# A change to a kernel

A Trainium2 kernel in raw Bass. Each change is traced through the code before it is run; then its result is given, and at the end why.

## The inputs

From the reference program:

~~~python
kernel_name = 'mk_decoder_postln_d2_seqx_r4_5a7e97'
~~~

The reference program's inputs, by name, type and shape:

~~~text
x: float32 [8, 256, 256]
ctx_1024: float32 [8, 256, 256]
L0_attn_in_proj: float32 [256, 64]
L0_attn_out_proj: float32 [64, 256]
L0_attn_frequencies: float32 [64]
L0_attn_decays: float32 [64]
L0_attn_ss_W: float32 [256, 256]
L0_attn_ss_b: float32 [256]
L0_attn_gate_W: float32 [256, 256]
L0_attn_gate_b: float32 [256]
L0_attn_fin_W: float32 [256, 256]
L0_attn_fin_b: float32 [256]
L0_xattn_Wq: float32 [256, 256]
L0_xattn_Wk: float32 [256, 256]
L0_xattn_Wv: float32 [256, 256]
L0_xattn_Wo: float32 [256, 256]
L0_ffn_w_up: float32 [8, 1024, 256]
L0_ffn_w_down: float32 [8, 256, 1024]
L0_ffn_b_up: float32 [8, 1024]
L0_ffn_b_down: float32 [8, 256]
L0_ffn_w_router: float32 [8, 256]
L1_attn_w_qkv: float32 [256, 768]
L1_xattn_Wq: float32 [256, 256]
L1_xattn_bq: float32 [256]
L1_xattn_Wk: float32 [256, 256]
L1_xattn_bk: float32 [256]
L1_xattn_Wv: float32 [256, 256]
L1_xattn_bv: float32 [256]
L1_xattn_Wo: float32 [256, 256]
L1_xattn_bo: float32 [256]
L1_ffn_rw1: float32 [256, 256]
L1_ffn_rb1: float32 [256]
L1_ffn_rw2: float32 [256, 8]
L1_ffn_rb2: float32 [8]
L1_ffn_we1: float32 [8, 256, 1024]
L1_ffn_be1: float32 [8, 1024]
L1_ffn_we2: float32 [8, 1024, 256]
L1_ffn_be2: float32 [8, 256]
~~~

## The kernel

This version passes the check below. Parts that the changes do not touch are left out, as marked.

~~~python
from contextlib import ExitStack
import numpy as np
import concourse.bass as bass
from concourse import mybir
F32 = mybir.dt.float32
BF16 = mybir.dt.bfloat16
I32 = mybir.dt.int32
U32 = mybir.dt.uint32
ALU = mybir.AluOpType
ACT = mybir.ActivationFunctionType
AX = mybir.AxisListType
P = 128
B, S, D = 8, 256, 256
N = B * S
NT = N // P
QT = S // P
KC = D // P
NH, DK = 16, 16
HP = NH // 2
STATES = 64
FFT = 2 * S
NF = FFT // P
E, U, TOPK = 8, 1024, 2
# ... lines 24 to 28 left out
STEP = 16
class Core:
# ... lines 31 to 41 left out
    def ps(self, name, shape=(P, 512), dtype=F32):
        return self.stack.enter_context(self.nc.psum_tensor(name, list(shape), dtype))
# ... lines 44 to 46 left out
def fold(ap, n):
    return ap.rearrange("p (n c) -> p n c", n=n)
def spread(ap, n, axis):
    shape = list(ap.shape)
    shape.insert(axis, n)
    return ap.unsqueeze(axis).broadcast_to(shape)
# ... lines 53 to 58 left out
def wait_reuse(engine, sem, value):
    if not (isinstance(value, int) and value <= 0):
        engine.wait_ge(sem, value)
def each_batch(engine, body, last=(B - 1) * STEP):
# ... lines 63 to 65 left out
class Norm:
    def __init__(self, core, tag):
# ... lines 68 to 72 left out
        self.summed = core.sem(f"{tag}_summed")
# ... lines 74 to 79 left out
    def vector_moments(self, nc, dve, i):
        dve.wait_ge(self.summed, i + STEP)
        for qt in range(QT):
# ... lines 83 to 86 left out
        for qt in range(QT):
# ... lines 88 to 98 left out
        for qt in range(QT):
# ... lines 100 to 103 left out
def kernel_spectrum(nc, a, g, mx, load_rest):
    with ExitStack() as stack:
        core = Core(nc, stack)
# ... lines 107 to 122 left out
        k_ps = core.ps("k_ps")
# ... lines 124 to 132 left out
        with nc.Block() as block:
# ... lines 134 to 145 left out
            def _(act):
                act.wait_ge(loaded, 5 * 16)
                nc.scalar.activation(mode[:, 2:3], mode[:, 0:1], ACT.Exp).then_inc(decayed, 1)
# ... lines 149 to 159 left out
            def _(dve):
# ... lines 161 to 188 left out
                nc.vector.tensor_tensor(modes[:, :], wave[:, :], decay_env[:, :], ALU.mult).then_inc(v, 1)
# ... lines 190 to 226 left out
def mixer_phase(nc, a, g, mx):
    with ExitStack() as stack:
        core = Core(nc, stack)
        xb = core.sb("m_xb", [P, QT, D])
        xT = core.sb("m_xT", [P, KC, S])
# ... lines 232 to 238 left out
        norm = Norm(core, "m")
        ps_xT, ps_re, ps_im, ps_gate, ps_y, ps_ss, ps_out = (core.ps(f"m_ps{n}") for n in range(7))
        xb_ready, xT_ps, xT_ready, u_ps, prod_ready, yf_ready = (
            core.sem(f"m_{n}") for n in ("xb_ready", "xT_ps", "xT_ready", "u_ps", "prod_ready", "yf_ready"))
# ... lines 243 to 245 left out
        last_base = (B - 1) * STEP
        with nc.Block() as block:
            @block.gpsimd
            def _(pool):
                def take(j):
                    wait_reuse(pool, u_ps, j)
                    nc.gpsimd.tensor_copy(xb[:, :, :].rearrange("p t c -> p (t c)"), batch_of(g.x_all, j))\
                        .then_inc(xb_ready, STEP)
# ... lines 254 to 260 left out
                def back(i):
                    wait_reuse(pool, norm.summed, i)
                    nc.gpsimd.tensor_tensor(xr[:, :, :], fold(batch_of(g.x_all, i), QT),
                                            spread(mx.fin_b[:, :], QT, 1), ALU.add).then_inc(xr_ready, STEP)
# ... lines 265 to 282 left out
            def _(pe):
                def front(j):
                    pe.wait_ge(xb_ready, j + STEP)
                    wait_reuse(pe, xT_ready, j)
# ... lines 287 to 290 left out
                    last.then_inc(xT_ps, STEP)
# ... lines 292 to 298 left out
                def gate(j):
                    pe.wait_ge(xT_ready, j + STEP)
# ... lines 301 to 307 left out
                def inverse(i):
# ... lines 309 to 324 left out
                def project(i):
                    pe.wait_ge(mix_ready, i + STEP)
                    wait_reuse(pe, norm.summed, i)
# ... lines 328 to 335 left out
                def batch(i):
                    inverse(i)
# ... lines 338 to 340 left out
                    project(i)
                each_batch(pe, batch, last_base - STEP)
                inverse(last_base)
                state(last_base)
                project(last_base)
            @block.scalar
            def _(act):
                def take(j):
                    act.wait_ge(xT_ps, j + STEP)
                    wait_reuse(act, gate_ps, j)
                    nc.scalar.activation(xT[:, :, :], fold(ps_xT[:, :], KC), ACT.Copy).then_inc(xT_ready, STEP)
# ... lines 352 to 358 left out
                def back(i):
                    act.wait_ge(y_ps, i + STEP)
                    wait_reuse(act, ss_ps, i)
                    nc.scalar.activation(yT[:, :, :], fold(ps_y[:, :], KC), ACT.Copy).then_inc(yT_ready, STEP)
# ... lines 363 to 376 left out
                each_batch(act, batch, last_base - STEP)
                back(last_base)
                state(last_base)
            @block.vector
            def _(dve):
                def spectrum(j):
                    dve.wait_ge(u_ps, j + STEP)
                    wait_reuse(dve, yf_ready, j)
                    nc.vector.tensor_tensor(prod[:, 0, :], ps_re[:, :], mx.spec_re[:, :], ALU.mult)
                    nc.vector.tensor_tensor(prod[:, 1, :], ps_im[:, :], mx.spec_im[:, :], ALU.mult)
                    nc.vector.tensor_tensor(prod[:, 2, :], ps_re[:, :], mx.spec_im[:, :], ALU.mult)
                    nc.vector.tensor_tensor(prod[:, 3, :], ps_im[:, :], mx.spec_re2[:, :], ALU.mult)\
                        .then_inc(prod_ready, STEP)
                def back(i):
                    dve.wait_ge(out_ps, i + STEP)
                    dve.wait_ge(xr_ready, i + STEP)
                    wait_reuse(dve, norm.done, i)
                    nc.vector.tensor_tensor(norm.y[:, :, :], fold(ps_out[:, :], QT), xr[:, :, :], ALU.add)\
                        .then_inc(norm.summed, STEP)
                    norm.vector_moments(nc, dve, i)
                    norm.vector_scale(nc, dve, i, g.x_all)
# ... lines 398 to 401 left out
                each_batch(dve, batch, last_base - STEP)
                back(last_base)
def attention_phase(nc, a, g, tag, w, *, cross, causal, top, project, scale,
                    loads=()):
    UNITS = QT * HP
    HALF = UNITS // KC
    PAIRS = HP // KC
# ... lines 409 to 414 stand in the diff
    def keys(qt):
        return qt + 1 if causal else QT
    with ExitStack() as stack:
        core = Core(nc, stack)
        xb = core.sb(f"{tag}_xb", [P, QT, D])
        xT = core.sb(f"{tag}_xT", [P, KC, S])
        cT = core.sb(f"{tag}_cT", [P, KC, S]) if cross else xT
        qT = core.sb(f"{tag}_qT", [P, KC, S])
        kz = core.sb(f"{tag}_kz", [P, KC, 2 if top else NH // KC, S])
        val = core.sb(f"{tag}_val", [P, QT, HP * 4 * DK])
        prob = core.sb(f"{tag}_prob", [P, PROBS, 2, S])
        if top:
            turned_weights = core.sb(f"{tag}_probT", [P, TURNED, 2, QT, P])
        else:
            group_weights = [core.sb(f"{tag}_probT{qt}", [P, GROUP, 2, keys(qt), P]) for qt in range(QT)]
        sums = core.sb(f"{tag}_sums", [P, PROBS, 2])
        inverse = core.sb(f"{tag}_inverse", [P, PROBS, 2])
        neg_max = core.sb(f"{tag}_neg_max", [P, 4, 2])
        ctxT = core.sb(f"{tag}_ctxT", [P, KC, S])
        if top:
            top8 = core.sb(f"{tag}_top8", [P, 2, 2, KEPT // 8, 8])
            top_exp = core.sb(f"{tag}_top_exp", [P, 2, KEPT])
            scores = core.sb(f"{tag}_scores", [P, 2, 2, S])
            rest = core.sb(f"{tag}_rest", [P, 2, 2, 2, S])
            kept = core.sb(f"{tag}_kept", [P, 2, 2, S])
            bk = core.sb(f"{tag}_bk_masked", [P, KC, 2])
        bq = core.sb(f"{tag}_bq_scaled", [P, KC]) if w.bq is not None else None
# ... lines 442 to 455 stand in the diff
        last_base = (B - 1) * STEP
        def probT(u):
            if top:
# ... lines 459 to 469 stand in the diff
                def load(j):
                    wait_reuse(sp, v_ps, j)
                    b_rows = KC * P // STEP
                    src = a["ctxT"][bass.ds(j * b_rows, KC * P), :]
                    sp.dma_start(cT[:, :, :], src.rearrange("(k p) s -> p k s", p=P)).then_inc(cT_loaded, 16)
                for load_more in loads:
                    load_more(sp)
# ... lines 477 to 479 left out
            def _(pool):
                def take(j):
                    wait_reuse(pool, xT_ps, j)
                    nc.gpsimd.tensor_copy(xb[:, :, :].rearrange("p t c -> p (t c)"), batch_of(g.x_all, j))\
                        .then_inc(xb_ready, STEP)
                def residual(i):
                    wait_reuse(pool, norm.done, i)
                    if w.bo is None:
                        nc.gpsimd.tensor_copy(norm.y[:, :, :].rearrange("p t c -> p (t c)"),
                                              batch_of(g.x_all, i)).then_inc(xr_ready, STEP)
                    else:
                        nc.gpsimd.tensor_tensor(norm.y[:, :, :], fold(batch_of(g.x_all, i), QT),
# ... lines 492 to 501 stand in the diff
                        n = S
                    else:
                        n = keys(unit(u)[1]) * P
                    pool.wait_ge(inverse_ready, i + u + 1)
                    nc.gpsimd.tensor_tensor(slot[:, :, 0:n], slot[:, :, 0:n],
                                            spread(inverse[:, u % PROBS, :], n, 2), ALU.mult)\
                        .then_inc(p_ready, 1)
# ... lines 509 to 574 stand in the diff
                        last = nc.tensor.matmul(out[:, :, qt * P:(qt + 1) * P], g.ident16[:, :],
                                                g.causal16[:, :, :], start=False, stop=True)
                    last.then_inc(s_ps, 1)
                def turn(i, u):
                    n_keys = keys(unit(u)[1])
                    pe.wait_ge(p_ready, i + u + 1)
                    wait_reuse(pe, pt_ready, i + u - 1)
                    for h in range(2):
                        for kt in range(n_keys):
                            c = (h * QT + kt) * P
                            last = nc.tensor.transpose(t_bank[u % 2][:, c:c + P],
                                                       prob[:, u % PROBS, h, kt * P:(kt + 1) * P], g.ident[:, :])
                    last.then_inc(tp_ps, 1)
                def gather(i, u):
                    m, qt, j = unit(u)
# ... lines 590 to 656 stand in the diff
                    act.wait_ge(w.loaded, w.loads)
                    nc.scalar.mul(bq[:, :], w.bq[:, :], scale).then_inc(bq_ready, 1)
                    act.wait_ge(bq_ready, 1)
                if top:
                    act.wait_ge(bk_ready, 1)
                act.wait_ge(val_zeroed, 1)
                def take_x(j):
                    act.wait_ge(xT_ps, j + STEP)
                    wait_reuse(act, v_ps, j)
# ... lines 666 to 672 stand in the diff
                    else:
                        last = nc.scalar.activation(qT[:, m, :], j_bank[m][:, 0:S], ACT.Identity,
                                                    bias=bq[:, m:m + 1], scale=scale)
                    last.then_inc(q_ready, HALF)
                    if top:
                        for h in range(2):
# ... lines 679 to 684 stand in the diff
                    for t in range(QT):
# ... lines 686 to 709 stand in the diff
                    wait_reuse(act, subtracted, i + u - 1)
                    wait_reuse(act, tp_ps, i + u - 1)
                    nc.scalar.mul(neg_max[:, u % 4, :], top8[:, u % 2, :, 0, 0], -1.0).then_inc(neg_ready, 1)
                    act.wait_ge(neg_ready, i + u + 1)
                    for h in range(2):
                        last = nc.scalar.activation(kept[:, u % 2, h, :], scores[:, u % 2, h, :], ACT.Exp,
                                                    bias=neg_max[:, u % 4, h:h + 1])
                    last.then_inc(kept_ready, 1)
                    for h in range(2):
                        nc.scalar.activation(top_exp[:, h, :], top8[:, u % 2, h, :, :].rearrange("p r c -> p (r c)"),
                                             ACT.Exp, bias=neg_max[:, u % 4, h:h + 1],
                                             accum_out=sums[:, u % PROBS, h:h + 1])
                    for h in range(2):
                        last = nc.scalar.activation(prob[:, u % 2, h, :], rest[:, u % 2, 1, h, :], ACT.Exp,
                                                    bias=neg_max[:, u % 4, h:h + 1])
                    last.then_inc(dropped_ready, 1)
                def turned(i, u):
                    act.wait_ge(tp_ps, i + u + 1)
                    wait_reuse(act, av_ps, i + u + 1 - TURNED)
                    nc.scalar.activation(probT(u).rearrange("p h k c -> p (h k c)"),
# ... lines 730 to 766 stand in the diff
                    turned(last_base, UNITS - 1)
# ... lines 768 to 778 stand in the diff
                    for t in range(QT):
# ... lines 780 to 796 stand in the diff
                    wait_reuse(dve, av_ps, i + GROUP * ((u - TURNED) // GROUP + 1))
                    src = t_bank[u % 2][:, :].rearrange("p (h k c) -> p h k c", h=2, k=QT)
                    nc.vector.tensor_copy(probT(u), src[:, :, 0:n_keys, :])\
                        .then_inc(pt_ready, 1)
                def select(i, u):
                    dve.wait_ge(s_read, i + u + 1)
                    wait_reuse(dve, dropped_ready, i + u - 1)
# ... lines 804 to 807 left out
                    for r in range(rounds):
                        src = [scores[:, u % 2, h, :] if r == 0 else rest[:, u % 2, (r - 1) % 2, h, :]
                               for h in range(2)]
                        for h in range(2):
# ... lines 812 to 814 left out
                            nc.vector.max(top8[:, u % 2, h, r, :], src[h]).then_inc(top_step, 1)
                        for h in range(2):
                            dve.wait_ge(top_step, base + 4 * r + 1 + h)
                            dve.sem_inc(carrier, 1)
                            last = nc.vector.match_replace(rest[:, u % 2, r % 2, h, :],
                                                           top8[:, u % 2, h, r, :], src[h], NEG)
                            last.then_inc(*((top_step, 1) if (r, h) != (rounds - 1, 1) else (topk_ready, 1)))
                def add(i):
                    dve.wait_ge(o_ps, i + STEP)
                    dve.wait_ge(xr_ready, i + STEP)
                    nc.vector.tensor_tensor(norm.y[:, :, :], fold(j_bank[0][:, :], QT), norm.y[:, :, :], ALU.add)\
                        .then_inc(norm.summed, STEP)
                dve.wait_ge(w.loaded, w.loads)
                if top:
                    for m in range(KC):
# ... lines 830 to 865 stand in the diff
def route_phase(nc, a, g, tag, w, r, xs):
    with ExitStack() as stack:
        core = Core(nc, stack)
        xb = core.sb(f"{tag}_xb", [P, QT, D])
        xT = core.sb(f"{tag}_xT", [P, KC, S])
        hid = core.sb(f"{tag}_hid", [P, KC, S]) if w.rw1 is not None else xT
# ... lines 872 to 886 left out
        xT_bank, hid_bank, logit_bank, sum_bank = (core.ps(f"{tag}_b{n}") for n in range(4))
        xb_ready, xT_ps, xT_ready, hid_ps, hid_ready, logit_ps, logit_ready = (
            core.sem(f"{tag}_{n}") for n in ("xb_ready", "xT_ps", "xT_ready", "hid_ps", "hid_ready", "logit_ps",
# ... lines 890 to 896 left out
        with nc.Block() as block:
# ... lines 898 to 912 left out
            def _(pool):
                def batch(i):
                    wait_reuse(pool, xT_ps, i)
                    nc.gpsimd.tensor_copy(xb[:, :, :].rearrange("p t c -> p (t c)"), batch_of(g.x_all, i))\
                        .then_inc(xb_ready, STEP)
# ... lines 918 to 936 left out
            def _(pe):
                pe.wait_ge(w.loaded, w.loads)
                def batch(i):
                    pe.wait_ge(xb_ready, i + STEP)
                    wait_reuse(pe, xT_ready, i)
                    for k in range(KC):
                        for t in range(QT):
                            last = nc.tensor.transpose(xT_bank[:, k * S + t * P:k * S + (t + 1) * P],
                                                       xb[:, t, k * P:(k + 1) * P], g.ident[:, :])
                    last.then_inc(xT_ps, STEP)
                    pe.wait_ge(xT_ready, i + STEP)
# ... lines 948 to 968 left out
            def _(act):
                def batch(i):
                    act.wait_ge(xT_ps, i + STEP)
                    wait_reuse(act, logit_ps, i)
                    nc.scalar.activation(xT[:, :, :], fold(xT_bank[:, :], KC), ACT.Copy).then_inc(xT_ready, STEP)
# ... lines 974 to 981 left out
                nc.scalar.activation(gap[:, 1, :], gap[:, 0, :], ACT.Exp).then_inc(exp_ready, 1)
            @block.vector
            def _(dve):
# ... lines 985 to 989 left out
                def batch(i):
# ... lines 991 to 993 left out
                    src = fold(logit_bank[:, 0:QT * E], QT)
                    if w.rb2 is None:
                        nc.vector.tensor_copy(out, src).then_inc(logit_ready, STEP)
# ... lines 997 to 1000 left out
                dve.wait_ge(logit_ready, B * STEP)
# ... lines 1002 to 1035 left out
                src, other, reach = 3, 4, 1
                while reach < E:
# ... lines 1038 to 1040 left out
                    src, other, reach = other, (5 if other == 4 else 4), 2 * reach
# ... lines 1042 to 1068 left out
def expert_phase(nc, a, g, tag, r, xs, ys, func):
    with ExitStack() as stack:
        core = Core(nc, stack)
# ... lines 1072 to 1085 left out
        with nc.Block() as block:
# ... lines 1087 to 1099 left out
            def _(pe):
# ... lines 1101 to 1119 left out
                def turn(j):
                    for c in range(CH):
                        pe.wait_ge(hid_ready, j * CH + c + 1)
                        if c == 0:
                            wait_reuse(pe, hidT_ready, j * CH)
                        for n in range(UC // CH):
                            last = nc.tensor.transpose(t_bank[c][:, n * P:(n + 1) * P],
                                                       hid[:, c * 512 + n * P:c * 512 + (n + 1) * P], g.ident[:, :])
                        last.then_inc(hidT_ps, 1)
# ... lines 1129 to 1156 left out
            def _(act):
# ... lines 1158 to 1164 left out
                def result(j):
                    act.wait_ge(down_ps, j + 1)
                    wait_reuse(act, y_stored, j * 16)
                    nc.scalar.activation(y[:, :], y_bank[:, 0:D], ACT.Copy).then_inc(y_ready, 1)
# ... lines 1169 to 1175 left out
            def _(dve):
                def take(j):
                    dve.wait_ge(xgT_ps, j + 1)
                    wait_reuse(dve, up_ps, j * CH)
                    nc.vector.tensor_copy(xgT[:, :, :], fold(x_bank[:, 0:KC * P], KC)).then_inc(xgT_ready, 1)
                def turned(j):
                    for c in range(CH):
                        dve.wait_ge(hidT_ps, j * CH + c + 1)
                        if c == 0:
                            wait_reuse(dve, down_ps, j)
                        half = UC // CH
                        nc.vector.tensor_copy(hidT[:, c * half:(c + 1) * half, :], fold(t_bank[c][:, :], half))\
                            .then_inc(hidT_ready, 1)
# ... lines 1189 to 1196 left out
def combine_phase(nc, a, g, tag, r, ys, twice, out, extra):
    with ExitStack() as stack:
        core = Core(nc, stack)
        rows = core.sb(f"{tag}_rows", [P, 2, TOPK, QT, D])
        index = core.sb(f"{tag}_index", [P, 2, TOPK, QT], U32)
        part = core.sb(f"{tag}_part", [P, 2, QT, D])
        norm = Norm(core, tag)
# ... lines 1204 to 1210 left out
        with nc.Block() as block:
            @block.gpsimd
            def _(pool):
                def gather(j, s):
                    for k in range(TOPK):
                        col = j // (STEP // QT) + k * NT
                        last = nc.gpsimd.tensor_copy(index[:, s, k, :], r.slots[:, bass.ds(col, QT)])
                    last.then_inc(index_ready, STEP)
                    pool.wait_ge(index_ready, j + STEP)
                    pool.sem_inc(carrier, 1)
                    for k in range(TOPK):
                        for qt in range(QT):
                            pool.indirect_dma_start(
                                out=rows[:, s, k, qt, :], out_offset=None, in_=ys[:, :],
                                in_offset=bass.IndirectOffsetOnAxis(ap=index[:, s, k, qt:qt + 1], axis=0))\
                                .then_inc(gathered[s], 16)
# ... lines 1227 to 1235 left out
            def _(dve):
                def pair(p):
                    for s in range(2):
# ... lines 1239 to 1241 left out
                        wait_reuse(dve, norm.done, i)
# ... lines 1243 to 1258 left out
                        last.then_inc(norm.summed, STEP)
# ... lines 1260 to 1265 left out
            def _(sp):
                if extra is not None:
                    extra(sp)
                if out is not None:
                    def batch(i):
                        sp.wait_ge(norm.done, i + STEP)
                        sp.dma_start(out[bass.ds(i * (S // STEP), S), :]
                                     .rearrange("(t p) c -> p t c", p=P),
                                     fold(batch_of(g.x_all, i), QT)).then_inc(stored, 16)
                    each_batch(sp, batch)
                    sp.wait_ge(stored, B * 16)
class Weights:
    wq = wk = wv = wo = bq = bk = bv = bo = rw1 = rb1 = rb2 = router = None
    def __init__(self, core, a, tag, mats=(), cols=(), rows=(), narrow=()):
# ... lines 1280 to 1336 left out
        self.ident = core.sb("ident", [P, P])
# ... lines 1338 to 1342 left out
        self.head_mask = core.sb("head_mask", [P, NH // KC])
        self.iota = core.sb("iota", [P, ROUTED])
        self.minus_half = core.sb("minus_half", [P, QT])
        self.minus_one = core.sb("minus_one", [P, 2])
# ... lines 1347 to 1384 left out
def decoder(nc, a, out):
    xs = [nc.dram_tensor(f"xs{n}", (ROUTED * P, D), F32) for n in range(2)]
    ys = [nc.dram_tensor(f"ys{n}", (ROUTED * P, D), F32) for n in range(2)]
    with ExitStack() as stack:
        core = Core(nc, stack)
        g = Shared(nc, core, a)
        with ExitStack() as first:
            w0 = Weights(Core(nc, first), a, "c0", mats=(("wq", "L0_wqT"), ("wk", "L0_wkT"),
                                                         ("wv", "L0_wvT"), ("wo", "L0_woT")))
            with ExitStack() as early:
                mx = Mixer(Core(nc, early))
                def load_first(sp):
# ... lines 1397 to 1399 left out
                    for n in range(2):
                        sp.dma_start(xs[n].rearrange("(t p) c -> p t c", p=P),
                                     spread(g.zeros[:, :], ROUTED, 1)).then_inc(g.zeroed, 16)
# ... lines 1403 to 1405 left out
            attention_phase(nc, a, g, "c0", w0, cross=True, causal=True, top=False, project=True,
                            scale=DK ** -0.5)
        experts(nc, a, g, 0, xs[0], ys[0], out)
        with ExitStack() as second:
# ... lines 1410 to 1412 left out
            attention_phase(nc, a, g, "s1", ws, cross=False, causal=False, top=False, project=False,
                            scale=D ** -0.5, loads=(ws.load, prefetch))
        with ExitStack() as third:
# ... lines 1416 to 1418 left out
            attention_phase(nc, a, g, "c1", wc, cross=True, causal=False, top=True,
                            project=True, scale=DK ** -0.5, loads=(wc.load,))
# ... lines 1421 to 1423 left out
        core = Core(nc, stack)
# ... lines 1425 to 1436 left out
def _laid_out(i):
# ... lines 1438 to 1442 left out
    turn = 2 * np.pi * np.outer(t, f) / FFT
# ... lines 1444 to 1497 left out
~~~

## The check

Each version is built for the chip and then run in the instruction-level simulator with its race detector on. The run must end, and the outputs must be finite and agree with the reference within bounds. A version can fail by a data race, a semaphore race, a deadlock, NaN or inf, wrong values, a read of memory that it has not written, or a refusal by the build. The simulator fills memory that was never written with NaN and refuses most reads of bytes that still belong to an earlier tile.

## Change 1, to the kernel above

~~~diff
--- before.py
+++ after.py
@@ -409,6 +409,8 @@
     GROUP = 1 if top else PAIRS
     PROBS = 2 if top else 4
     TURNED = 2 * GROUP
+    LAG = 1 if top else 2
+    AHEAD = 2 if top else 3
     def unit(u):
         u %= UNITS
         return u // HALF, u // PAIRS % QT, u % PAIRS
@@ -442,14 +444,14 @@
         carrier = core.sem(f"{tag}_carrier")
         bq_ready = core.sem(f"{tag}_bq_ready")
         norm = Norm(core, tag)
-        s_bank = [core.ps(f"{tag}_s{n}") for n in range(2)]
+        s_banks = [core.ps(f"{tag}_s{n}") for n in range(AHEAD)]
         t_bank = [core.ps(f"{tag}_t{n}") for n in range(2)]
-        o_bank = [core.ps(f"{tag}_o{n}") for n in range(KC)]
+        o_banks = [core.ps(f"{tag}_o{n}") for n in range(5 - AHEAD - 1)]
         j_bank = [core.ps(f"{tag}_j{n}") for n in range(2)]
-        names = ("xb_ready cT_loaded xT_ps xT_ready q_ready k_ps k_ready v_ps v_ready s_ps s_read "
+        names = ("xb_ready cT_loaded xT_ps xT_ready q_ready qk_ps k_ready v_ps v_ready s_ps s_read "
                  "max_ready topk_ready top_step neg_ready kept_ready dropped_ready subtracted inverse_ready p_ready tp_ps "
                  "pt_ready av_ps ctx_ready o_ps xr_ready val_zeroed bk_ready").split()
-        (xb_ready, cT_loaded, xT_ps, xT_ready, q_ready, k_ps, k_ready, v_ps, v_ready, s_ps, s_read,
+        (xb_ready, cT_loaded, xT_ps, xT_ready, q_ready, qk_ps, k_ready, v_ps, v_ready, s_ps, s_read,
          max_ready, topk_ready, top_step, neg_ready, kept_ready, dropped_ready, subtracted, inverse_ready, p_ready, tp_ps,
          pt_ready, av_ps, ctx_ready, o_ps, xr_ready, val_zeroed, bk_ready) = (
             core.sem(f"{tag}_{n}") for n in names)
@@ -459,11 +461,17 @@
                 return turned_weights[:, u % TURNED, :, :, :]
             _, qt, j = unit(u)
             return group_weights[qt][:, j, :, :, :]
+        def s_bank(n, u):
+            return s_banks[(UNITS * n + u) % AHEAD]
+        def o_bank(m):
+            return o_banks[m][:, 0:S] if len(o_banks) == KC else o_banks[0][:, m * S:(m + 1) * S]
         def batches(engine, body):
-            body(0, True, False)
-            with engine.Fori(STEP, last_base - STEP + 1, STEP) as i:
-                body(i, False, False)
-            body(last_base, False, True)
+            body(0, 0, True, False)
+            assert (B - 2) % AHEAD == 0
+            with engine.Fori(STEP, last_base - AHEAD * STEP + 1, AHEAD * STEP) as i:
+                for n in range(AHEAD):
+                    body(i + n * STEP if n else i, (n + 1) % AHEAD, False, False)
+            body(last_base, (B - 1) % AHEAD, False, True)
         with nc.Block() as block:
             @block.sync
             def _(sp):
@@ -492,10 +500,10 @@
                                                 spread(w.bo[:, :], QT, 1), ALU.add).then_inc(xr_ready, STEP)
                 def weights(i, u):
                     slot = prob[:, u % PROBS, :, :]
-                    pool.wait_ge(dropped_ready if top else s_read, i + u + 1)
-                    nc.gpsimd.tensor_tensor(inverse[:, u % PROBS, :], sums[:, u % PROBS, :],
-                                            g.minus_one[:, :], ALU.pow).then_inc(inverse_ready, 1)
                     if top:
+                        pool.wait_ge(dropped_ready, i + u + 1)
+                        nc.gpsimd.tensor_tensor(inverse[:, u % PROBS, :], sums[:, u % PROBS, :],
+                                                g.minus_one[:, :], ALU.pow).then_inc(inverse_ready, 1)
                         nc.gpsimd.tensor_tensor(slot, kept[:, u % 2, :, :], slot, ALU.subtract)\
                             .then_inc(subtracted, 1)
                         pool.wait_ge(subtracted, i + u + 1)
@@ -509,66 +517,68 @@
                 nc.gpsimd.memset(val[:, :, :], 0.0).then_inc(val_zeroed, 1)
                 pool.wait_ge(w.loaded, w.loads)
                 take(0)
-                def body(i, first, last):
+                def body(i, n, first, last):
                     for u in range(UNITS):
                         weights(i, u)
-                        if u == 1 and not first:
-                            residual(i - STEP)
                         if u == 3 and not last:
                             take(i + STEP)
-                        if u == 7 and not first:
+                        if u == 8 and not first:
                             norm.pool_rstd(nc, pool, i - STEP, g.minus_half)
+                        if u == 12:
+                            residual(i)
                 batches(pool, body)
-                residual(last_base)
                 norm.pool_rstd(nc, pool, last_base, g.minus_half)
             @block.tensor
             def _(pe):
                 def turn_x(j):
                     pe.wait_ge(xb_ready, j + STEP)
-                    wait_reuse(pe, q_ready, j)
-                    wait_reuse(pe, k_ready, j)
+                    wait_reuse(pe, v_ready, j)
                     for k in range(KC):
                         for t in range(QT):
                             last = nc.tensor.transpose(j_bank[1][:, k * S + t * P:k * S + (t + 1) * P],
                                                        xb[:, t, k * P:(k + 1) * P], g.ident[:, :])
                     last.then_inc(xT_ps, STEP)
-                def project_qk(j, m):
+                def project_q(j, m):
                     if m == 0:
                         pe.wait_ge(xT_ready, j + STEP)
                         if cross:
                             pe.wait_ge(cT_loaded, j + STEP)
-                    wait_reuse(pe, v_ready, j + HALF * m)
+                        wait_reuse(pe, norm.summed, j - STEP)
+                    else:
+                        pe.wait_ge(v_ready, j + HALF)
                     for k in range(KC):
-                        last = nc.tensor.matmul(j_bank[m][:, 0:S], w.wq[:, k * D + m * P:k * D + (m + 1) * P],
-                                                xT[:, k, :], start=k == 0, stop=k == KC - 1)
+                        nc.tensor.matmul(j_bank[m][:, 0:S], w.wq[:, k * D + m * P:k * D + (m + 1) * P],
+                                         xT[:, k, :], start=k == 0, stop=k == KC - 1)
+                def project_k(j, m):
                     for k in range(KC):
                         last = nc.tensor.matmul(j_bank[m][:, S:2 * S], w.wk[:, k * D + m * P:k * D + (m + 1) * P],
                                                 cT[:, k, :], start=k == 0, stop=k == KC - 1)
-                    last.then_inc(k_ps, HALF)
-                def project_v(j, m):
-                    if m == 1:
-                        wait_reuse(pe, norm.summed, j)
-                    for t in range(QT):
-                        for k in range(KC):
-                            last = nc.tensor.matmul(j_bank[1 - m][:, t * P:(t + 1) * P],
-                                                    cT[:, k, t * P:(t + 1) * P],
-                                                    w.wv[:, k * D + m * P:k * D + (m + 1) * P],
-                                                    start=k == 0, stop=k == KC - 1)
-                    last.then_inc(v_ps, HALF)
-                def score(i, u):
+                    last.then_inc(qk_ps, HALF)
+                def project_v(j, m, t):
+                    if m == 1 and t == 0:
+                        pe.wait_ge(q_ready, j + STEP)
+                        pe.wait_ge(k_ready, j + STEP)
+                    for k in range(KC):
+                        last = nc.tensor.matmul(j_bank[1][:, t * P:(t + 1) * P], cT[:, k, t * P:(t + 1) * P],
+                                                w.wv[:, k * D + m * P:k * D + (m + 1) * P],
+                                                start=k == 0, stop=k == KC - 1)
+                    if t == QT - 1:
+                        last.then_inc(v_ps, HALF)
+                def score(i, n, u):
                     m, qt, j = unit(u)
                     if u % HALF == 0:
                         pe.wait_ge(q_ready, i + u + HALF)
-                        pe.wait_ge(k_ready, i + u + HALF)
-                    wait_reuse(pe, s_read, i + u - 1)
-                    n = keys(qt) * P
-                    out = fold(s_bank[u % 2][:, :], 2)[:, :, 0:n]
+                    if qt == 0 and (not top or j == 0):
+                        pe.wait_ge(k_ready, i + u // HALF * HALF + (HALF if top else 2 * j + 2))
+                    wait_reuse(pe, s_read, i + u + 1 - AHEAD)
+                    seen = keys(qt) * P
+                    out = fold(s_bank(n, u)[:, :], 2)[:, :, 0:seen]
                     if top:
                         rows = slice(32 * j, 32 * j + 32)
-                        moving = kz[rows, m, :, 0:n]
+                        moving = kz[rows, m, :, 0:seen]
                     else:
                         rows = slice(0, P)
-                        moving = kz[:, m, 2 * j:2 * j + 2, 0:n]
+                        moving = kz[:, m, 2 * j:2 * j + 2, 0:seen]
                     last = nc.tensor.matmul(out, qT[rows, m, qt * P:(qt + 1) * P], moving,
                                             start=True, stop=not causal)
                     if causal:
@@ -590,67 +600,71 @@
                     pe.wait_ge(pt_ready, i + u + 1)
                     if (u + 1) % HALF == GROUP % HALF:
                         pe.wait_ge(v_ready, i + (u // HALF + 1) * HALF)
-                        wait_reuse(pe, ctx_ready, i + (u // HALF - 1) * HALF)
+                        wait_reuse(pe, ctx_ready, i + (u // HALF + 1 - len(o_banks)) * HALF)
                     steps = [(h, kt) for h in range(2) for kt in range(keys(qt))]
                     for h, kt in steps:
                         for member in range(u - GROUP + 1, u + 1):
                             pair = unit(member)[2]
                             at = ((m * PAIRS + pair) * 2 + h) * 2 * DK
                             last = nc.tensor.matmul(
-                                o_bank[m][32 * pair:32 * pair + 32, qt * P:(qt + 1) * P],
+                                o_bank(m)[32 * pair:32 * pair + 32, qt * P:(qt + 1) * P],
                                 val[:, kt, at:at + 2 * DK], probT(member)[:, h, kt, :],
                                 start=(h, kt) == steps[0], stop=(h, kt) == steps[-1])
                     last.then_inc(av_ps, GROUP)
-                def tail(i, ahead=True):
-                    pe.wait_ge(ctx_ready, i + STEP)
-                    if ahead:
-                        pe.wait_ge(q_ready, i + STEP + HALF)
-                        pe.wait_ge(k_ready, i + STEP + HALF)
-                    else:
-                        pe.wait_ge(v_ready, i + STEP)
-                    for qt in range(QT):
-                        for k in range(KC):
-                            piece = ctxT[:, k, qt * P:(qt + 1) * P]
-                            if project:
-                                last = nc.tensor.matmul(j_bank[0][:, qt * D:(qt + 1) * D], piece,
-                                                        w.wo[:, k * D:(k + 1) * D], start=k == 0, stop=k == KC - 1)
-                            else:
-                                last = nc.tensor.transpose(j_bank[0][:, qt * D + k * P:qt * D + (k + 1) * P],
-                                                           piece, g.ident[:, :])
-                    last.then_inc(o_ps, STEP)
+                def tail(i, qt):
+                    if qt == 0:
+                        pe.wait_ge(ctx_ready, i + STEP)
+                    for k in range(KC):
+                        piece = ctxT[:, k, qt * P:(qt + 1) * P]
+                        if project:
+                            last = nc.tensor.matmul(j_bank[0][:, qt * D:(qt + 1) * D], piece,
+                                                    w.wo[:, k * D:(k + 1) * D], start=k == 0, stop=k == KC - 1)
+                        else:
+                            last = nc.tensor.transpose(j_bank[0][:, qt * D + k * P:qt * D + (k + 1) * P],
+                                                       piece, g.ident[:, :])
+                    if qt == QT - 1:
+                        last.then_inc(o_ps, STEP)
+                def behind(i, first, u):
+                    if u >= LAG or not first:
+                        turn(i, u - LAG)
+                    if (u - LAG) % GROUP == 0 and (u > LAG or not first):
+                        gather(i, u - LAG - 1)
                 pe.wait_ge(w.loaded, w.loads)
                 pe.wait_ge(val_zeroed, 1)
                 turn_x(0)
-                project_qk(0, 0)
-                project_v(0, 0)
-                score(0, 0)
-                score(0, 1)
-                def body(i, first, last):
+                project_q(0, 0)
+                project_k(0, 0)
+                project_v(0, 0, 0)
+                project_v(0, 0, 1)
+                for u in range(AHEAD):
+                    score(0, 0, u)
+                def body(i, n, first, last):
                     for u in range(UNITS):
-                        if u + 2 < UNITS or not last:
-                            score(i, u + 2)
+                        if u + AHEAD < UNITS or not last:
+                            score(i, n, u + AHEAD)
                         if u == 1:
-                            project_qk(i, 1)
-                        if u == 3 and not first:
-                            tail(i - STEP)
-                        if u == 5:
-                            project_v(i, 1)
-                        if u == 8 and not last:
+                            project_q(i, 1)
+                        if u == 2:
+                            project_k(i, 1)
+                        if u in (4, 5) and not first:
+                            tail(i - STEP, u - 4)
+                        if u in (7, 8):
+                            project_v(i, 1, u - 7)
+                        if u == 9 and not last:
                             turn_x(i + STEP)
                         if u == 10 and not last:
-                            project_qk(i + STEP, 0)
-                        if u == 12 and not last:
-                            project_v(i + STEP, 0)
-                        if u >= 1 or not first:
-                            turn(i, u - 1)
-                        if (u - 1) % GROUP == 0 and (u >= 2 or not first):
-                            gather(i, u - 2)
+                            project_q(i + STEP, 0)
+                        if u == 11 and not last:
+                            project_k(i + STEP, 0)
+                        if u in (12, 13) and not last:
+                            project_v(i + STEP, 0, u - 12)
+                        behind(i, first, u)
                 batches(pe, body)
-                turn(last_base, UNITS - 1)
-                if GROUP == 1:
-                    gather(last_base, UNITS - 2)
+                for u in range(UNITS, UNITS + LAG):
+                    behind(last_base, False, u)
                 gather(last_base, UNITS - 1)
-                tail(last_base, ahead=False)
+                for qt in range(QT):
+                    tail(last_base, qt)
             @block.scalar
             def _(act):
                 if w.bq is not None:
@@ -666,7 +680,7 @@
                     nc.scalar.activation(xT[:, :, :], fold(j_bank[1][:, :], KC), ACT.Copy)\
                         .then_inc(xT_ready, STEP)
                 def queries(j, m):
-                    act.wait_ge(k_ps, j + (m + 1) * HALF)
+                    act.wait_ge(qk_ps, j + (m + 1) * HALF)
                     wait_reuse(act, s_ps, j + (m - 1) * HALF)
                     if w.bq is None:
                         last = nc.scalar.activation(qT[:, m, :], j_bank[m][:, 0:S], ACT.Copy, scale=scale)
@@ -679,6 +693,13 @@
                             last = nc.scalar.activation(kz[:, m, h, :], j_bank[m][:, S:2 * S], ACT.Identity,
                                                         bias=bk[:, m, h:h + 1], scale=g.pair_mask[:, h:h + 1])
                         last.then_inc(k_ready, HALF)
+                def key_rows(j, m, pair):
+                    if pair == 0:
+                        act.wait_ge(qk_ps, j + (m + 1) * HALF)
+                        wait_reuse(act, s_ps, j + (m - 1) * HALF)
+                    for h in (2 * pair, 2 * pair + 1):
+                        nc.scalar.activation(kz[:, m, h, :], j_bank[m][:, S:2 * S], ACT.Copy,
+                                             scale=g.head_mask[:, h:h + 1]).then_inc(k_ready, 1)
                 def values(j, m):
                     act.wait_ge(v_ps, j + (m + 1) * HALF)
                     wait_reuse(act, av_ps, j + (m - 1) * HALF)
@@ -686,24 +707,24 @@
                         width = PAIRS * 4 * DK
                         out = val[:, t, m * width:(m + 1) * width].rearrange(
                             "p (pair group c) -> p pair group c", pair=PAIRS, c=DK)[:, :, 0:4:3, :]
-                        src = j_bank[1 - m][:, t * P:(t + 1) * P].rearrange(
+                        src = j_bank[1][:, t * P:(t + 1) * P].rearrange(
                             "p (pair head c) -> p pair head c", pair=PAIRS, c=DK)
                         last = nc.scalar.activation(out, src, ACT.Copy)
                     last.then_inc(v_ready, HALF)
-                def exponentials(i, u):
-                    n = keys(unit(u)[1]) * P
+                def exponentials(i, n, u):
+                    seen = keys(unit(u)[1]) * P
                     act.wait_ge(max_ready, i + u + 1)
                     wait_reuse(act, tp_ps, i + u + 1 - PROBS)
                     for h in range(2):
-                        last = nc.scalar.activation(prob[:, u % PROBS, h, 0:n],
-                                                    s_bank[u % 2][:, h * S:h * S + n], ACT.Exp,
+                        last = nc.scalar.activation(prob[:, u % PROBS, h, 0:seen],
+                                                    s_bank(n, u)[:, h * S:h * S + seen], ACT.Exp,
                                                     bias=neg_max[:, u % 4, h:h + 1],
                                                     accum_out=sums[:, u % PROBS, h:h + 1])
                     last.then_inc(s_read, 1)
-                def copy_scores(i, u):
+                def copy_scores(i, n, u):
                     act.wait_ge(s_ps, i + u + 1)
                     wait_reuse(act, kept_ready, i + u - 1)
-                    nc.scalar.activation(scores[:, u % 2, :, :], fold(s_bank[u % 2][:, :], 2), ACT.Copy)\
+                    nc.scalar.activation(scores[:, u % 2, :, :], fold(s_bank(n, u)[:, :], 2), ACT.Copy)\
                         .then_inc(s_read, 1)
                 def top_exponentials(i, u):
                     act.wait_ge(topk_ready, i + u + 1)
@@ -730,37 +751,45 @@
                                          t_bank[u % 2][:, :], ACT.Copy).then_inc(pt_ready, 1)
                 def context(i, m):
                     act.wait_ge(av_ps, i + (m + 1) * HALF)
-                    wait_reuse(act, o_ps, i)
-                    nc.scalar.activation(ctxT[:, m, :], o_bank[m][:, 0:S], ACT.Copy).then_inc(ctx_ready, HALF)
+                    if m == 0:
+                        wait_reuse(act, o_ps, i)
+                    nc.scalar.activation(ctxT[:, m, :], o_bank(m), ACT.Copy).then_inc(ctx_ready, HALF)
                 take_x(0)
                 queries(0, 0)
+                if not top:
+                    for pair in range(PAIRS):
+                        key_rows(0, 0, pair)
                 if w.bv is None:
                     values(0, 0)
                 if top:
-                    copy_scores(0, 0)
-                def body(i, first, last):
+                    copy_scores(0, 0, 0)
+                def body(i, n, first, last):
                     for u in range(UNITS):
                         if top:
                             if u + 1 < UNITS or not last:
-                                copy_scores(i, u + 1)
+                                copy_scores(i, n, u + 1)
                             top_exponentials(i, u)
                             if u >= 1 or not first:
                                 turned(i, u - 1)
                         else:
-                            exponentials(i, u)
-                        if u == 2:
+                            exponentials(i, n, u)
+                        if u == 3:
                             if not first:
                                 context(i - STEP, 1)
                             queries(i, 1)
-                        if u == 6 and w.bv is None:
+                        if not top and u in (3, 4, 5, 6):
+                            key_rows(i, 1, u - 3)
+                        if u == 9 and w.bv is None:
                             values(i, 1)
-                        if u == 9 and not last:
+                        if u == 10 and not last:
                             take_x(i + STEP)
-                        if u == 10:
+                        if u == 11:
                             context(i, 0)
-                        if u == 11 and not last:
+                        if u == 12 and not last:
                             queries(i + STEP, 0)
-                        if u == 13 and not last and w.bv is None:
+                        if not top and u in (12, 13, 14, 15) and not last:
+                            key_rows(i + STEP, 0, u - 12)
+                        if u == 14 and not last and w.bv is None:
                             values(i + STEP, 0)
                 batches(act, body)
                 if top:
@@ -768,11 +797,6 @@
                 context(last_base, 1)
             @block.vector
             def _(dve):
-                def key_rows(j, m):
-                    dve.wait_ge(q_ready, j + (m + 1) * HALF)
-                    wait_reuse(dve, s_ps, j + (m - 1) * HALF)
-                    nc.vector.tensor_tensor(kz[:, m, :, :], spread(j_bank[m][:, S:2 * S], NH // KC, 1),
-                                            spread(g.head_mask[:, :], S, 2), ALU.mult).then_inc(k_ready, HALF)
                 def values(j, m):
                     dve.wait_ge(v_ps, j + (m + 1) * HALF)
                     wait_reuse(dve, av_ps, j + (m - 1) * HALF)
@@ -780,17 +804,21 @@
                         width = PAIRS * 4 * DK
                         out = val[:, t, m * width:(m + 1) * width].rearrange(
                             "p (pair group c) -> p pair group c", pair=PAIRS, c=DK)[:, :, 0:4:3, :]
-                        src = j_bank[1 - m][:, t * P:(t + 1) * P].rearrange(
+                        src = j_bank[1][:, t * P:(t + 1) * P].rearrange(
                             "p (pair head c) -> p pair head c", pair=PAIRS, c=DK)
                         bias = w.bv[:, m * P:(m + 1) * P].rearrange(
                             "p (pair head c) -> p pair head c", pair=PAIRS, c=DK)
                         last = nc.vector.tensor_tensor(out, src, bias, ALU.add)
                     last.then_inc(v_ready, HALF)
-                def maxima(i, u):
-                    n = keys(unit(u)[1]) * P
+                def maxima(i, n, u):
+                    seen = keys(unit(u)[1]) * P
                     dve.wait_ge(s_ps, i + u + 1)
-                    nc.vector.tensor_reduce(neg_max[:, u % 4, :], fold(s_bank[u % 2][:, :], 2)[:, :, 0:n],
+                    nc.vector.tensor_reduce(neg_max[:, u % 4, :], fold(s_bank(n, u)[:, :], 2)[:, :, 0:seen],
                                             AX.X, ALU.max, negate=True).then_inc(max_ready, 1)
+                def invert(i, u):
+                    dve.wait_ge(s_read, i + u + 1)
+                    nc.vector.reciprocal(inverse[:, u % PROBS, :], sums[:, u % PROBS, :])\
+                        .then_inc(inverse_ready, 1)
                 def turned(i, u):
                     n_keys = keys(unit(u)[1])
                     dve.wait_ge(tp_ps, i + u + 1)
@@ -830,36 +858,37 @@
                         last = nc.vector.tensor_scalar(bk[:, m, :], g.pair_mask[:, :], w.bk[:, m:m + 1], None,
                                                        ALU.mult)
                     last.then_inc(bk_ready, 1)
-                else:
-                    key_rows(0, 0)
                 dve.wait_ge(val_zeroed, 1)
                 if w.bv is not None:
                     values(0, 0)
-                def body(i, first, last):
+                if not top:
+                    maxima(0, 0, 0)
+                def body(i, n, first, last):
                     for u in range(UNITS):
                         if top:
                             select(i, u)
                         else:
-                            maxima(i, u)
-                            if u >= 2 or not first:
-                                turned(i, u - 2)
-                            if u == 2:
-                                key_rows(i, 1)
-                            if u == 11 and not last:
-                                key_rows(i + STEP, 0)
-                        if u == 4 and not first:
+                            if u + 1 < UNITS or not last:
+                                maxima(i, n, u + 1)
+                            if u >= 1 or not first:
+                                invert(i, u - 1)
+                            if u > LAG or not first:
+                                turned(i, u - LAG - 1)
+                        if u == 6 and not first:
                             add(i - STEP)
+                        if u == 7 and not first:
                             norm.vector_moments(nc, dve, i - STEP)
-                        if u == 6 and w.bv is not None:
+                        if u == 9 and w.bv is not None:
                             values(i, 1)
-                        if u == 9 and not first:
+                        if u == 10 and not first:
                             norm.vector_scale(nc, dve, i - STEP, g.x_all)
-                        if u == 13 and not last and w.bv is not None:
+                        if u == 14 and not last and w.bv is not None:
                             values(i + STEP, 0)
                 batches(dve, body)
                 if not top:
-                    turned(last_base, UNITS - 2)
-                    turned(last_base, UNITS - 1)
+                    invert(last_base, UNITS - 1)
+                    for u in range(UNITS, UNITS + LAG + 1):
+                        turned(last_base, u - LAG - 1)
                 add(last_base)
                 norm.vector_moments(nc, dve, last_base)
                 norm.vector_scale(nc, dve, last_base, g.x_all)
~~~

### Trace

1. Hunks in order.
 - Constants: LAG and AHEAD are 1 and 2 when top, else 2 and 3.
 - PSUM: s_banks holds AHEAD banks, o_banks holds 5-AHEAD-1, t and j two each. k_ps becomes qk_ps.
 - `s_bank(n, u)`, `o_bank(m)` and an unrolled `batches`.
 - Pool: inversion is kept only for top; residual moves to u==12, rstd to u==8.
 - PE: project_qk is split into q and k, project_v per t and all in j_bank[1], tail per qt, new `behind`, and slot numbers move (turn_x 9, project_q 10, project_k 11).
 - ACT: key_rows arrives, exponentials takes n, context and take_x move (take_x to u==10).
 - DVE: key_rows leaves, `invert` arrives, maxima runs one unit ahead, turned trails by LAG+1.

2. Do the loop and the banks fit? B=8, STEP=16, last_base=112, UNITS=16, HALF=8, PAIRS=4. With AHEAD=3 the Fori runs 16 to 65 by 48: i=16, 64, covering batches 1-3 and 4-6. With AHEAD=2 it is 16, 48, 80. Both asserts hold (6%3, 6%2). Phase n is (batch % AHEAD) in every copy, and 16n+u continues across a batch end, so score(i,n,16) and the next batch's unit 0 name one bank. Banks: 3+2+1+2=8 and 2+2+2+2=8. This closes.

3. Is the shared o bank safe (not top)? gather(11) waits `ctx_ready` >= i+(1+1-1)*8 = i+8, which is context(i,0). gather(i,3) waits i+0, which is context(i-16,1). The Trainium skill's PSUM page says a start clears the bits of the bank by quadrant. Each quadrant holds one open group, because the four members sit at 32*pair and m=1 starts only after m=0 is evacuated. Closed.

4. Score slots, not top. score(u) waits s_read >= i+u-2, so exponentials(u-3) has read bank u%3, and it had waited for max_ready. neg_max[u%4] is rewritten by maxima(u) after s_ps u+1, which implies exponentials(u-3) is done. sums and inverse use four slots: exponentials(u) waits tp_ps >= i+u-3, so turn(u-4) has run behind p_ready, which follows inverse_ready. invert(i,-1) reads slot 3, the slot of unit 15. The epilogue adds invert(15) and turned(13..15). Closed.

5. j_bank[0]: removed waits. tail(i-16) at u=4 once waited q_ready and k_ready. score(i,3), issued at PE u=0, waits k_ready >= i+8, and score(i,0) waited q_ready >= i+8, so queries(i,0) and all key rows have read. project_q(j,0) waits `norm.summed` >= j-16 = i, set by add(i-16). The final tail(112) must follow add(96): DVE waits `summed` at the head of vector_moments, and later pt_ready values then reach gather. Closed.

6. j_bank[1]: project_q(i,1) waits v_ready >= i+8; project_v(i,1,0) waits q_ready and k_ready >= i+16 (2 increments by 4 pairs = 8 per half); turn_x(j) waits v_ready >= j; project_v(j,0) follows project_q's wait for xT_ready. Each overwrite follows its readers.

7. Residual at pool u=12 waits norm.done >= i, from vector_scale at DVE u=10; that needs pool_rstd at pool u=8, whose weights(8) needs an inverse made by DVE u=9 (not top), or dropped_ready from select(8) (top). No cycle here.

8. Do slots close for top=False? PE u=9 turn_x needs values(i,1) at ACT or DVE u=9, which needs project_v at PE u=8. PE u=10 project_q needs take_x at ACT u=10. Before take_x, ACT runs exponentials(10): tp_ps >= i+7 means turn(6), at PE u=8. Then context(i,0) at ACT u=11 needs gather(7), at PE u=10, behind project_q, which take_x has released. turned runs on DVE here, so ACT never waits for the newest turn. Closed for c0 and s1.

9. Same question for top=True, LAG=1, where ACT itself runs turned. ACT body at u=10, in order: `copy_scores(i, n, u + 1)`, `top_exponentials(i, u)`, `turned(i, u - 1)`, and only later `take_x(i + STEP)`. turned(i,9) opens with `act.wait_ge(tp_ps, i + u + 1)`, that is tp_ps >= i+10. In PE, tp_ps is incremented only in turn; turn(i, u-LAG) lies in `behind(i, first, u)`, the last line of each trip. After PE u=9 the last is turn(i,8), so tp_ps = i+9.

10. PE body at u=10: score(12), then `project_q(i + STEP, 0)`, then behind with turn(i,9). project_q with m==0 first does `pe.wait_ge(xT_ready, j + STEP)`, j=i+16. For i=0: xT_ready >= 32. take_x(0) has given 16; the next 16 come only from take_x(16), at ACT u=10 after turned(0,9). ACT waits for tp_ps >= 10, whose increment stands in PE after the xT_ready wait.

11. Can anything else break the circle? Could PE be a trip further on? No: one queue, and the wait holds the later turn. Could ACT issue take_x first? No, program order. xT_ready has no other increment in the attention code. The condition `not last` holds for i=0, so the first batch of c1 meets it. In the removed lines take_x stood at ACT u==9, behind turned(8) from PE u=9, one trip before the project at u==10. The move of take_x to 10 removed that trip; for top=False step 8 shows why it does no harm.

12. Is there a related circle one trip earlier? turn_x at PE u=9 waits v_ready >= i+16. If w.bv is None in c1, values(i,1) is at ACT u=9 behind turned(i,8), while turn(i,8) stands behind turn_x: the same circle. wc's declaration is left out, so that variant is not decided; with bv, values is on DVE u=9 behind select(9), which needs copy_scores(9) from ACT u=8 and passes. Either way top=True stops.

13. Weighing: c0, the experts and s1 show no fault on the printed lines. The call with `top=True` (tag c1) stops in its first batch at PE u=10 against ACT u=10, or at u=9, on every schedule. No wrong access was found ahead of it. The forecast is a deadlock in the top-k attention.

Verdict before the run: it deadlocks (chance of passing: 4 in 100).

### Result

The version deadlocked.

~~~text
DeadlockException: Deadlock detected!
simulate(): machine quiescent with 7 timeline(s) still parked — deadlock:
  Core 0: PE waits for ACT, ACT waits for PE.
  The program has branches, so an instruction said to be still to come may never run.
  Core 0: PE is stuck at I-8882 (EventSemaphore, just before kernel.py:550): c1_xT_ready (Sem118) is 16 and must be >= 32. ACT I-9994 (Activation, kernel.py:680) would add 16, but comes 3 instructions after I-9990, where ACT is stuck; 2 more instructions would add to it.
  Core 0: ACT is stuck at I-9990 (EventSemaphore, just before kernel.py:750): c1_tp_ps (Sem135) is 9 and must be >= 10. PE I-8890 (Matmult, kernel.py:595) would add 1, but comes 7 instructions after I-8882, where PE is stuck; 54 more instructions would add to it.
  Core 0: SP is stuck at I-16872 (FusedRegOps, just before kernel.py:482): c1_v_ps (Sem122) is 16 and must be >= 32. PE I-8930 (Matmult, kernel.py:562) would add 8, but comes 39 instructions after I-8882, where PE is stuck; 5 more instructions would add to it.
  Core 0: DVE is stuck at I-11608 (EventSemaphore, just before kernel.py:843): c1_s_read (Sem125) is 12 and must be >= 13. ACT I-9997 (Activation, kernel.py:727) would add 1, but comes 5 instructions after I-9990, where ACT is stuck; 51 more instructions would add to it.
  Core 0: PL is stuck at I-8291 (TensorTensor, kernel.py:505): c1_dropped_ready (Sem131) is 11 and must be >= 12. ACT I-10008 (Activation, kernel.py:744) would add 1, but comes 13 instructions after I-9990, where ACT is stuck; 52 more instructions would add to it.
~~~

## Trying a fix

Steps 9 to 11 found this fault: `c1_xT_ready` stays 16 on PE, which needs 32 from `take_x`, while `c1_tp_ps` stays 9 on ACT, which needs 10 from `turn`. The repair must let the top-k `take_x` go before `turned(i, 9)`; one trip earlier suffices.

~~~diff
--- before.py
+++ after.py
@@ -782,5 +782,5 @@
                         if u == 9 and w.bv is None:
                             values(i, 1)
-                        if u == 10 and not last:
+                        if u == (9 if top else 10) and not last:
                             take_x(i + STEP)
                         if u == 11:
~~~

At ACT u=9 `take_x` follows `turned(i, 8)`, whose turn ends PE u=9 after `turn_x`; PE u=10 then finds `xT_ready`. Its `v_ps` count stands since PE u=8. PE had already passed `turn_x`, so the circle of step 12 is absent. Later top waits fall a trip behind their suppliers: `qk_ps` 11 to 12, `v_ps` 13 to 14, `q_ready` 12 to 14. The main risk is a hidden race in later c1 batches or left-out lines. Chance of passing: 88 in 100.

The patched version passed the check.

The run confirms that `take_x(i + STEP)` at u==9 for top breaks the circle; the patched version was not run on a chip. The patch cures the fault and adds no wait, but gives up the change's later slot for top. The forecast's "fall a trip behind" is one short for `q_ready`: 12 to 14 is two. Its "must" was also too strict: with `take_x` left at u==10, putting `project_q(i + STEP, 0)` on PE behind `turn(i, 9)` would break this circle as well. For a top call without `w.bv`, `values(i, 1)` at ACT u==9 would keep step 12's circle with `turn_x`.

## Why change 1 failed

The deciding rule is that an engine runs its queue in program order, so a wait can be met only if its increment does not stand behind a wait that needs this engine's later work. It comes from the code's program order and the message.

Before the change `take_x` stood at u==9, where the newest turn that ACT had waited for was turn(8) of PE u=9.

A chip would be harmed too: the Trainium skill's page on debugging hangs lists an unsatisfiable set of semaphore waits as a cause, so the run would likely hang.

The trace in hindsight. The forecast before the run of the change was right; steps 9 and 10 decided it.

Step 7 has a false phrase: "dropped_ready from select(8)". That semaphore is raised on ACT by `last.then_inc(dropped_ready, 1)` in `top_exponentials`; `select` raises topk_ready. Step 5's "score(i,3), issued at PE u=0" holds for AHEAD=3 only; with top it is issued at u=1, and score(i,0) already waits k_ready >= i+8.

Step 12 rested on the left-out weights. The failing run settles it for c1: PE got past turn_x at u=9 and stopped at project_q, so values did not block it. The patched version leaves turn(8) behind turn_x, and its pass bears this out.

To carry over. When a software-pipelined kernel's per-trip slots are moved, find the trip in which each wait's increment stands, follow the waits that stand before that increment on its engine, and see that the chain, over however many engines, does not come back to work behind the first wait. Do so for every call variant, since here the same step was safe with the copy on DVE and circular with it on ACT.
